# A change to a kernel

A Trainium2 kernel in raw Bass. Each change is traced through the code before it is run; then its result is given, and at the end why.

## The inputs

From the reference program:

~~~python
kernel_name = 'mk_adaln_ffn_d4_seqx_r4_2f38bd'
~~~

The reference program's inputs, by name, type and shape:

~~~text
x: float32 [32, 64, 1024]
cond_128: float32 [32, 128]
fside_S_0: float32 [64]
L0_cond_W0: float32 [128, 128]
L0_cond_b0: float32 [128]
L0_cond_W1: float32 [128, 128]
L0_cond_b1: float32 [128]
L0_cond_W2: float32 [128, 8]
L0_cond_b2: float32 [8]
L0_cond_weight: float32 [8, 64, 64, 1]
L0_cond_bias_k: float32 [8, 64]
L0_ffn_route_w: float32 [8, 1024]
L0_ffn_A: float32 [8, 16, 1024]
L0_ffn_Bw: float32 [8, 1024, 16]
L1_cond_weight: float32 [64, 16, 9]
L1_cond_c_weight: float32 [64, 128]
L1_ffn_weight: float32 [1024, 1024]
L1_ffn_bias: float32 [1024]
L2_cond_weight: float32 [64, 16, 9]
L2_cond_c_weight: float32 [64, 128]
L2_ffn_base_w: float32 [1024, 1024]
L2_ffn_base_b: float32 [1024]
L2_ffn_A: float32 [64, 1024]
L2_ffn_B: float32 [16, 1024, 64]
L2_ffn_router_w: float32 [16, 1024]
L3_cond_W0: float32 [128, 128]
L3_cond_b0: float32 [128]
L3_cond_W1: float32 [128, 128]
L3_cond_b1: float32 [128]
L3_cond_W2: float32 [128, 8]
L3_cond_b2: float32 [8]
L3_cond_weight: float32 [8, 64, 64, 1]
L3_cond_bias_k: float32 [8, 64]
L3_ffn_gate_w: float32 [1024, 8]
L3_ffn_up_w: float32 [1024, 2048]
L3_ffn_down_w: float32 [2048, 1024]
L3_ffn_fc1_w: float32 [1024, 512]
L3_ffn_fc2_w: float32 [512, 1024]
L3_ffn_expert_w: float32 [512, 512]
L3_ffn_ln_gamma: float32 [1024]
L3_ffn_ln_beta: float32 [1024]
~~~

## The kernel

This version passes the check below. Parts that the changes do not touch are left out, as marked.

~~~python
from contextlib import ExitStack
import concourse.bass as bass
from concourse import mybir
F32 = mybir.dt.float32
F32R = mybir.dt.float32r
ALU = mybir.AluOpType
ACT = mybir.ActivationFunctionType
AX = mybir.AxisListType
P = 128
BATCH, CH, D = 32, 64, 1024
NT = BATCH * CH // P
KC = D // P
HALF = D // 2
QC = HALF // P
COND = 128
NK = 8
TAPS, PAD, GROUPS = 9, 4, 4
GI = CH // GROUPS
E0, R0 = 8, 16
# ... lines 20 to 27 left out
PACK = [("cT", BATCH), ("w0_0", P), ("w0_1", P), ("w1_0", P), ("w1_1", P), ("w2_0", NK), ("w2_1", NK), ("b0_0", 1), ("b0_1", 1),
        ("b1_0", 1), ("b1_1", 1), ("cw", 2 * CH)]
KR = BATCH + NK
# ... lines 31 to 50 left out
class Scope:
# ... lines 52 to 57 left out
    def banks(self, name, n):
        return [self.ctx.enter_context(self.nc.psum_tensor(f"{name}{i}", [P, HALF], F32)) for i in range(n)]
# ... lines 60 to 62 left out
    def sems(self, names):
        return [self.semaphore(n) for n in names.split()]
# ... lines 65 to 69 left out
    def clear(self):
        numbers = sorted(sem.num for sem in self.owned)
# ... lines 72 to 93 left out
    both, high, low = tmp[:, 0, 0:2 * n], tmp[:, 1, 0:2 * n], tmp[:, 2, 0:2 * n]
# ... lines 95 to 121 left out
LEAD = 8
SLOTS = LEAD + 1
LAG0 = 5
XS = 4
TURN_AT = {s: LEAD + s - 4 for s in range(4, 4 + NT - LEAD)}
# ... lines 127 to 130 left out
def turning(t):
    return t % 2 if t < LEAD else 0
def first_buffers(nc):
    def at(name, address, shape, dt=F32):
        return place(nc, UPPER, name, address, shape, dt)
    names = {"pack": at("cond_pack", 198592, [P, sum(n for _, n in PACK)]), "rows": at("cond_rows", 201376, [BATCH, 2 * NK + 2 * CH])}
    names["agg"] = at("mix_sums", 128960, [2 * BATCH, CH * CH])
    free = 162336
    for name, shape in (("bk", [KR, P + CH]), ("h0", [P, 2 * BATCH]), ("h1", [P, 2 * BATCH]), ("lg", [BATCH, 2, NK]), ("ex", [BATCH, 2, NK]),
                        ("att", [BATCH, 2, KR]), ("m", [BATCH, 2]), ("z", [BATCH, 2]), ("rz", [BATCH, 2]), ("attT", [KR, 2 * BATCH]),
                        ("ctx12", [BATCH, 2 * CH]), ("bias3", [BATCH, CH]), ("scb", [P, KC]), ("den", [P, KC]), ("quo", [P, KC]),
# ... lines 142 to 150 left out
    names["hp"] = at("h_in", 224096, [P, SLOTS, P + E0])
    names["h"], names["wh"], names["whT"] = at("h_mixed", 190656, [P, P + E0]), at("wh", 191200, [P, P]), at("whT", 191712, [P, P])
    names["small"] = at("l0_small", 192224, [P, 24])
    return names
def phase_first(nc, K, A, SC):
    with ExitStack() as ctx:
        s_ = Scope(nc, ctx)
        buf = first_buffers(nc)
        pack, rows, agg, bk, h0, h1, lg, ex, att, m2, z, rz, attT, ctx12, bias3, scb, den, quo, scb127, tmp, xT, hp, h, wh, whT, small = [
            buf[n] for n in ("pack rows agg bk h0 h1 lg ex att m z rz attT ctx12 bias3 scb den quo scb127 tmp xT hp h wh whT small").split()]
        kern, wa, wb, X, Xs = K["kern"], K["l0_wa"], K["l0_wb"], K["X"] + [buf["X"]], K["Xs"] + [buf["Xs"]]
        x = K["y1T"][:].rearrange("p t k j -> p t (k j)")
        raw = x[:, LEAD:LEAD + KC, :]
        cut, at_ = {}, 0
        for name, n in PACK:
            cut[name] = pack[:, at_:at_ + n]
            at_ += n
# ... lines 168 to 173 stand in the diff
        (pm,) = s_.banks("pmix", 1)
        po = s_.banks("po", 2)
        pv = s_.banks("pv", 2)
        in_mm, mid_mm = (pm, pv[0]), (po[0], po[1])
        (pack_loaded, rows_loaded, kern_loaded, att_zeroed, ident_zeroed, ident_made, ones_made, desc_made, zeroed, edges, ctx_mm, ctx_out,
         mlp, gelus, mlp_step, exps, att_turned, bias_mm, bias0_out, bias3_out, agg_mm, agg_out, suma_mm, suma_out,
         w_step, rounded, turned, taken, scb_turned, scb_out) = s_.sems(
            "pack_loaded rows_loaded kern_loaded att_zeroed ident_zeroed ident_made ones_made desc_made mats_zeroed edges_zeroed ctx_mm "
            "ctx_out mlp_mm gelus mlp_step exps att_turned bias_mm bias0_out bias3_out agg_mm agg_out suma_mm suma_out "
            "w_step w_rounded w_turned w_taken scb_turned scb_out")
# ... lines 184 to 192 stand in the diff
        fc1T = A["fc1T"].rearrange("(l p) h -> p l h", p=P)
        block = s_.block()
        @block.sync
        def _(sp):
# ... lines 197 to 214 stand in the diff
                    sp.wait_ge(x1_made, 2 * (s + 1))
                    sp.dma_start(SC["x1"][s], x[:, s, :]).then_inc(x1_stored[s % 4], 16)
                    for c in SPLIT_AT.get(s, ()):
                        sp.wait_ge(turned, 2 * (c + 1))
                        x_in(LEAD + c)
                t = s if s < AHEAD else s - 1
                if s != AHEAD:
                    sp.wait_ge(x1_stored[t % 4], 16 * (t // 4 + 1))
                    if t >= XS:
                        sp.wait_ge(conv_done, 2 * (t - XS + 1))
                    elif t == XS - 1:
                        sp.wait_ge(h_mm, LEAD)
# ... lines 227 to 229 left out
        def _(pool):
            pool.memset(att[:], 0.0).then_inc(att_zeroed, 1)
            pool.memset(K["ident"][:], 0.0).then_inc(ident_zeroed, 1)
            pool.memset(K["ones"][:], 1.0).then_inc(ones_made, 1)
# ... lines 234 to 239 left out
            pool.wait_ge(ctx_out, 1)
            for i in range(2):
                pool.dma_start(SC["ctx"][i], ctx12[:, i * CH:(i + 1) * CH]).then_inc(stored_ctx, 16)
            pool.wait_ge(bias3_out, 1)
            pool.dma_start(SC["bias3"], bias3[:]).then_inc(stored_bias, 16)
            pool.wait_ge(agg_out, 8)
            for i in range(2):
                pool.dma_start(SC["mats"][i], agg[i * BATCH:(i + 1) * BATCH, :]).then_inc(stored_agg, 16)
            pool.wait_ge(zeroed, 1)
            pool.wait_ge(stored_agg, 32)
            src = SC["mats"][0].rearrange("(t b) (i o) -> b i t o", b=2, i=CH)
            for b in range(2):
                half = slice(b * CH, (b + 1) * CH)
                pool.dma_start(K["mats0"][half, :, half], src[b]).then_inc(mats_loaded, 16)
# ... lines 254 to 256 left out
            pool.wait_ge(h_mm, LEAD + 1)
            pool.dma_start(K["fcA"][:], fc1T[:, :, 0:4 * P]).then_inc(K["fc_loaded"], 16)
            pool.wait_ge(h_mm, LEAD + 3)
            pool.dma_start(K["exp"][:], A["L3_ffn_expert_w"].rearrange("(l p) m -> p l m", p=P)).then_inc(K["fc_loaded"], 16)
            pool.wait_ge(h_mm, NT)
# ... lines 262 to 267 left out
        def _(pe):
            def turn_x(t):
                pe.wait_ge(x_loaded[t % LEAD], 16 * (t // LEAD + 1))
                if t == 0:
                    pe.wait_ge(ident_made, 1)
                if t == LEAD:
                    pe.wait_ge(taken, 2 * KC)
                for i in range(2):
                    if t >= 1:
                        pe.wait_ge(xT_made, 2 * (t - 1) + i + 1)
                    for j in range(4):
                        k = 4 * i + j
                        last = pe.transpose(pt[i][:, j * P:(j + 1) * P], x[:, t, k * P:(k + 1) * P], K["ident"][:])
# ... lines 281 to 289 stand in the diff
                last.then_inc(h_mm, 1)
            def weight(c):
                pe.wait_ge(rounded, c + 1)
                for i in range(2):
                    if c:
                        pe.wait_ge(taken, 2 * (c - 1) + i + 1)
                    else:
                        pe.wait_ge(xT_made, 2 * LEAD)
                    for j in range(4):
                        k = 4 * i + j
                        last = pe.transpose(pt[i][:, j * P:(j + 1) * P], raw[:, c, k * P:(k + 1) * P], K["ident"][:])
                    last.then_inc(turned, 1)
            def turn_scales():
                for c in range(KC):
                    pe.transpose(pv[c // 4][:, (c % 4) * P:(c % 4 + 1) * P], scb127[:, c:c + 1].to_broadcast([P, P]),
                                 K["ident"][:]).then_inc(scb_turned, 1)
            def conv(t, b):
                if b == 0:
                    if t == 0:
                        pe.wait_ge(K["taps_loaded"], 16 * 4)
                        pe.wait_ge(scb_out, 2)
                    pe.wait_ge(X_loaded[t % XS], 16 * KC * (t // XS + 1))
                    pe.wait_ge(Xs_made, 2 * (t + 1))
                if t >= 1:
                    pe.wait_ge(y_made, 2 * (t - 1) + b + 1)
                conv_windows(pe, pv[b][:], K["taps"][0], X[t % XS], Xs[t % XS], b).then_inc(conv_done, 1)
            def early_latent(n):
                if n == 0:
                    pe.wait_ge(K["fc_loaded"], 16 * 4)
                    pe.wait_ge(xT_made, 2 * NT)
                for l in range(NLAT):
                    last = pe.matmul(pt[n][:], K["fcA"][:, l, n * P:(n + 1) * P], K["exp"][:, l, :], start=l == 0, stop=l == NLAT - 1)
                last.then_inc(early_mm, 1)
            pe.wait_ge(pack_loaded, 16)
# ... lines 324 to 365 stand in the diff
                if s < NT:
                    pe.wait_ge(hp_made, s + 1)
                    if s >= 1:
                        pe.wait_ge(route, RS * (s - 1) + 1)
                        pe.wait_ge(whT_made, s)
# ... lines 371 to 376 stand in the diff
                if s in HEAD_AT:
                    head(HEAD_AT[s])
                if s == LAG0 - 2:
                    turn_scales()
                if s in TURN_AT:
                    turn_x(TURN_AT[s])
                for c in SPLIT_AT.get(s, ()):
                    weight(c)
                if 0 <= s - 1 < NT:
# ... lines 386 to 391 stand in the diff
                        pe.matmul(po[i][:], whT[:], wb[:, i * HALF:(i + 1) * HALF], start=True, stop=True).then_inc(o_mm, 1)
                if s < NT:
                    pe.wait_ge(wh_made, s + 1)
                    if s >= 1:
                        pe.wait_ge(whT_made, s)
                    pe.transpose(pm[:, 2 * P:3 * P], wh[:], K["ident"][:]).then_inc(wh_turned, 1)
                if NT <= s < NT + EARLY:
                    early_latent(s - NT)
        @block.scalar
        def _(act):
            def turned_x(t):
                for i in range(2):
                    act.wait_ge(xT_mm, 2 * t + i + 1)
                    if t >= 2 and i == 0:
                        act.wait_ge(h_mm, t if t > LEAD else t - 1)
                    act.copy(xT[turning(t)][:, 4 * i:4 * i + 4, :], pt[i][:].rearrange("k (p o) -> k p o", p=4)).then_inc(xT_made, 1)
            def head_out(t):
                act.wait_ge(h_mm, t + 1)
# ... lines 410 to 444 stand in the diff
                t = s - LAG0 + 1
                if 0 <= t < NT:
                    act.wait_ge(X_loaded[t % XS], 16 * KC * (t // XS + 1))
                    if t >= XS:
                        act.wait_ge(conv_done, 2 * (t - XS + 1))
                    if t == 0:
                        act.wait_ge(edges, 2 * XS)
                    shift_windows(act, Xs[t % XS], X[t % XS], Xs_made)
                if s in TURN_AT:
                    turned_x(TURN_AT[s])
                for c in SPLIT_AT.get(s, ()):
                    for i in range(2):
                        act.wait_ge(turned, 2 * c + i + 1)
                        act.copy(K["cbT"][:, 4 * i:4 * i + 4, c * P:(c + 1) * P],
                                 pt[i][:].rearrange("p (k o) -> p k o", k=4)).then_inc(taken, 1)
                if s < NT:
                    act.wait_ge(wh_turned, s + 1)
                    if s >= 1:
                        act.wait_ge(o_mm, 2 * s)
                    act.copy(whT[:], pm[:, 2 * P:3 * P]).then_inc(whT_made, 1)
                t = {NT - 1: NT - 2, NT + 1: NT - 1}.get(s)
                if t:
                    act.wait_ge(x1_stored[t % 4], 16 * (t // 4 + 1))
                    act.wait_ge(conv_done, 2 * (t - XS + 1))
                    load_windows(act, SC["x1"], t, X[t % XS], X_loaded[t % XS], range(1, KC, 2))
                n = s - NT - 1
                if 0 <= n < EARLY:
                    act.wait_ge(early_mm, n + 1)
                    act.wait_ge(m_mm, NT)
                    act.copy(K["g_out"][:, n, :], pt[n][:]).then_inc(early_out, 1)
# ... lines 475 to 478 left out
        def _(dve):
# ... lines 480 to 490 left out
            def weight_round(c):
                dve.tensor_scalar(raw[:, c, :], raw[:, c, :], quo[:, c:c + 1], ROUND, ALU.mult, ALU.add).then_inc(w_step, 1)
                dve.wait_ge(w_step, W0 + QUOTS + c + 2)
                dve.tensor_scalar(raw[:, c, :], raw[:, c, :], ROUND, None, ALU.subtract).then_inc(rounded, 1)
            def conv_out(t, b):
                dve.wait_ge(conv_done, 2 * t + b + 1)
# ... lines 497 to 499 left out
                dve.tensor_tensor(K["y1T"][:, t, :, b * CH:(b + 1) * CH], pv[b][:].rearrange("k (p c) -> k p c", p=KC),
# ... lines 501 to 508 left out
            dve.tensor_tensor(ctx12[:], pv[1][0:BATCH, 0:2 * CH], fside, ALU.add).then_inc(ctx_out, 1)
            dve.wait_ge(mlp, 6)
            dve.tensor_tensor(lg[:].rearrange("b i k -> b (i k)"), pm[0:BATCH, 0:2 * NK], b2, ALU.add).then_inc(mlp_step, 1)
            dve.wait_ge(mlp_step, 1)
            dve.tensor_reduce(m2[:].unsqueeze(2), lg[:], AX.X, ALU.max).then_inc(mlp_step, 1)
            dve.wait_ge(mlp_step, 2)
            dve.tensor_tensor(lg[:], lg[:], m2[:].unsqueeze(2).to_broadcast([BATCH, 2, NK]), ALU.subtract).then_inc(mlp_step, 1)
            dve.wait_ge(exps, 1)
            dve.tensor_reduce(z[:].unsqueeze(2), ex[:], AX.X, ALU.add).then_inc(mlp_step, 1)
            dve.wait_ge(mlp_step, 4)
            dve.reciprocal(rz[:], z[:]).then_inc(mlp_step, 1)
            dve.wait_ge(mlp_step, 5)
            dve.wait_ge(att_zeroed, 1)
# ... lines 522 to 527 stand in the diff
                dve.tensor_copy(K["bias0"][half, :], pm[half, 0:BATCH].rearrange("o (t b) -> o b t", b=2)[:, b]).then_inc(bias0_out, 1)
            dve.tensor_copy(bias3[:], pm[0:BATCH, 2 * CH:3 * CH]).then_inc(bias3_out, 1)
            edge(Xs[XS - 1])
# ... lines 531 to 540 stand in the diff
                t = s - LAG0
                if t >= 0:
                    conv_out(t, 0)
                if s < NT:
                    at = RS * s
                    dve.wait_ge(m_mm, s + 1)
                    dve.scalar_tensor_tensor(out=h[:], in0=K["sumA"][:], scalar=K["bias0"][:, s:s + 1], in1=pm[:, 0:P + E0],
                                             op0=ALU.mult, op1=ALU.add).then_inc(route, 1)
                    dve.wait_ge(route, at + 1)
                    logits = h[:, P:P + E0]
                    dve.tensor_reduce(m, logits, AX.X, ALU.max).then_inc(route, 1)
                    dve.wait_ge(route, at + 2)
                    dve.scalar_tensor_tensor(out=key, in0=logits, scalar=m, in1=K["desc"][:, E2 - E0:E2], op0=ALU.is_ge,
                                             op1=ALU.mult).then_inc(route, 1)
                    dve.wait_ge(route, at + 3)
                    dve.tensor_reduce(kmax, key, AX.X, ALU.max).then_inc(route, 1)
                    dve.wait_ge(route, at + 4)
                    dve.tensor_scalar(gain, key, kmax, m, ALU.is_equal, ALU.mult).then_inc(route, 1)
                    dve.wait_ge(route, at + 5)
                    if s >= 1:
# ... lines 561 to 566 stand in the diff
                    conv_out(t, 1)
                    dve.wait_ge(y_made, 2 * (t + 1))
                    dve.tensor_reduce(K["top"][:, t, :].unsqueeze(2), K["y1T"][:, t, :, :], AX.X, ALU.max,
                                      apply_absolute_value=True).then_inc(topped, 1)
                if s == LAG0 - 1:
                    dve.wait_ge(scb_turned, KC)
                    for i in range(2):
                        dve.tensor_copy(K["scb_row"][:, i * HALF:(i + 1) * HALF], pv[i][:]).then_inc(scb_out, 1)
                if 0 <= s - 1 < NT:
                    slot = x[:, s - 1, :]
                    for i in range(2):
                        dve.wait_ge(o_mm, 2 * (s - 1) + i + 1)
                        half = slice(i * HALF, (i + 1) * HALF)
                        dve.tensor_tensor(slot[:, half], po[i][:], slot[:, half], ALU.add).then_inc(x1_made, 1)
            dve.wait_ge(topped, NT)
            dve.wait_ge(scb_out, 2)
def conv_windows(pe, out, taps, x, xs, b):
    rows = out.rearrange("k (p c) -> k p c", p=KC)
    for g in range(GROUPS):
        cols = rows[:, :, g * GI:(g + 1) * GI]
        pe.matmul(cols, x[:, b * GROUPS + g, :], taps[0][:, g, :], start=True, stop=False)
        last = pe.matmul(cols, xs[:, b * GROUPS + g, :], taps[1][:, g, :], start=False, stop=True)
    return last
def load_windows(sp, dram, t, dst, sem, parts=range(KC)):
    view = dram.rearrange("t (n c) (p k) -> t p c n k", n=2 * GROUPS, p=KC)
    for p in parts:
        sp.dma_start(dst[p * GI:(p + 1) * GI, :, :], view[t, p]).then_inc(sem, 16)
def shift_windows(act, xs, x, sem):
    act.copy(xs[0:CH, :, 0:P - 1], x[0:CH, :, 1:P]).then_inc(sem, 1)
    act.copy(xs[CH:P, :, 1:P], x[CH:P, :, 0:P - 1]).then_inc(sem, 1)
# ... lines 597 to 611 left out
def l0_buffers(s_):
# ... lines 613 to 617 left out
    names["l0_wb"] = s_.sb("l0_wb", [P, D])
    names["taps0"] = [s_.sb(f"taps0{i}", [P, GROUPS, P]) for i in range(2)]
    names["bias0"], names["sumA"] = s_.sb("bias0", [P, NT]), s_.sb("sumA", [P, P + E0])
    s_.sb("l0_locals", [P, SMALL - NT - P - E0 + 4 * D + D])
    names["l0_wa"] = s_.sb("l0_wa", [P, KC, P + E0])
# ... lines 623 to 632 left out
def l1_buffers(s_):
# ... lines 634 to 646 left out
    names["pf"], names["pv"] = s_.banks("pf", 2), s_.banks("pw", 2)
    return names
def phase_l1(nc, K, A, SC, s_, buf, ahead):
    y, X, Xs = K["y1T"], K["X"], K["Xs"]
    base_hi, base_lo = K["l2_base"]
    x1, x2, bias, y2, stage, mag, peak, row, tmp, pf, pv, pt, pb, pg = [buf[n] for n in (
        "x1 x2 bias y2 stage mag peak row tmp pf pv pt pb pg").split()]
# ... lines 654 to 658 left out
    (bias_loaded, base_loaded, kept, mag_made, peaked, turned, quoted, spread, scaled, rounded, z_hi, z_lo, f_mm, xb, x2_part, x2_made,
     Xs_made, conv_done, y2_made, base_rounded, base_rest, g_mm, g_out) = s_.sems(
# ... lines 661 to 672 left out
    def shift_tile(act, t):
        act.wait_ge(X_loaded[t % 3], 16 * KC * (t // 3 + 1))
        if t >= 3:
            act.wait_ge(conv_done, 2 * (t - 2))
        shift_windows(act, Xs[t % 3], X[t % 3], Xs_made)
    def conv_half(pe, t, b):
        if b == 0:
            pe.wait_ge(X_loaded[t % 3], 16 * KC * (t // 3 + 1))
            pe.wait_ge(Xs_made, 2 * (t + 1))
        if t >= 1:
            pe.wait_ge(y2_made, 2 * (t - 1) + b + 1)
        conv_windows(pe, pv[b][:], K["taps"][1], X[t % 3], Xs[t % 3], b).then_inc(conv_done, 1)
# ... lines 685 to 687 left out
    def conv_out_half(dve, t, b):
        dve.wait_ge(conv_done, 2 * t + b + 1)
# ... lines 690 to 693 left out
        dve.tensor_tensor(y2[:, t % 2, :, b * CH:(b + 1) * CH], pv[b][:].rearrange("k (p c) -> k p c", p=KC),
# ... lines 695 to 698 left out
    def sync(sp):
        sp.dma_start(bias[:], A["L1_ffn_bias"].partition_broadcast(P)).then_inc(bias_loaded, 16)
# ... lines 701 to 706 left out
        def windows_in(t):
            sp.wait_ge(x2_stored[t % 2], 16 * (t // 2 + 1))
            if t >= 3:
                sp.wait_ge(conv_done, 2 * (t - 2))
            load_windows(sp, SC["x2"], t, X[t % 3], X_loaded[t % 3])
        for s in range(NT):
# ... lines 713 to 715 left out
            if 0 <= t < KC:
                if t:
                    sp.wait_ge(base_rest, t)
                sp.dma_start(stage[:], A["l2_base"][:, t, :]).then_inc(base_loaded, 16)
# ... lines 720 to 729 left out
    def gpsimd(pool):
        ahead["tables"](pool)
# ... lines 732 to 745 left out
    def scalar(act):
        def high(t):
# ... lines 748 to 750 left out
            act.copy(z[t][0][:], y[:, t, :, :]).then_inc(z_hi, 1)
# ... lines 752 to 759 left out
        def latent_out(n):
            act.wait_ge(g_mm, n + 1 - EARLY)
            act.wait_ge(g_stored[n % 2], 16 * (n // 2))
            act.copy(gout[:, n % 2, :], pg[n % 2][:]).then_inc(g_out, 1)
# ... lines 764 to 780 left out
        for s in range(2, NT):
# ... lines 782 to 801 left out
            if 0 <= k < KC:
                act.wait_ge(base_loaded, 16 * (k + 1))
                act.wait_ge(z_lo, k + 1)
                act.copy(base_hi[:, k, :], stage[:]).then_inc(base_rounded, 1)
# ... lines 806 to 814 left out
    def vector(dve):
# ... lines 816 to 859 left out
        def scaled_out(t, h):
            half = slice(h * HALF, (h + 1) * HALF)
# ... lines 862 to 869 left out
        def residual(t, h):
            half = slice(h * HALF, (h + 1) * HALF)
# ... lines 872 to 948 left out
    def tensor(pe):
# ... lines 950 to 965 left out
        def product(t, h):
            if t >= 1:
                pe.wait_ge(x2_part, 2 * (t - 1) + h + 1)
            for k in range(KC):
                last = split_product(pe, pf[h][:], [v[:, k, :] for v in z[t]],
                                     [K["cbT"][:, k, h * HALF:(h + 1) * HALF]], k == 0, k == KC - 1)
# ... lines 972 to 1029 left out
    return dict(sync=sync, gpsimd=gpsimd, scalar=scalar, vector=vector, tensor=tensor, conv=conv, conv_out=conv_out,
                shift_tile=shift_tile, store_y2=store_y2, turned=turned, peaked=peaked, scaled=scaled, conv_done=conv_done,
                y2_made=y2_made, y2_stored=y2_stored, x2_stored=x2_stored, x2_made=x2_made, x2_part=x2_part, base_rest=base_rest, f_mm=f_mm, y2=y2)
def l2_buffers(nc, s_):
# ... lines 1034 to 1072 left out
    names["rT"] = [both(f"pair_rT{i}", (LAST, TABLES)[i], [P, HALF], 4 * HALF) for i in range(2)]
# ... lines 1074 to 1080 left out
    names["ea"], names["tr"], names["po"] = s_.banks("l2_ea", 2), s_.banks("l2_tr", 2), s_.banks("l2_po", 4)
# ... lines 1082 to 1095 left out
def l3_buffers(nc, s_):
# ... lines 1097 to 1103 left out
    names["x3b"], names["act_f"] = at("l3_x3b", slot(0), [P, 2, D]), at("hidden", slot(5), [P, 2, HALF])
# ... lines 1105 to 1114 left out
    names["pu"] = s_.ctx.enter_context(nc.psum_tensor("pu", [P, 4 * HALF], F32))
    names["pd"] = [s_.banks(f"pd{v}_", 2) for v in range(2)]
    return names
def phase_l2(nc, K, A, SC, s_, buf, first, prior):
    B, B_raw, y2s, y2, war, blank, lg, below, every, pos, expert_of, ids, G, Gd, res, brow, brow_raw, bias_tmp, val, taken, pick = [buf[n] for n in (
        "B B_raw y2s y2 war blank lg below every pos expert_of ids G Gd res brow brow_raw bias_tmp val taken pick").split()]
    half_tmp, rT, eo, x3, d, mats, bias3, y3, y3h, y, y_raw, ea, tr, po = [buf[n] for n in (
        "half_tmp rT eo x3 d mats bias3 y3 y3h y y_raw ea tr po").split()]
# ... lines 1123 to 1129 left out
    po = [po[0:2], po[2:4]]
    out_banks = [ea, po[1]]
    py = [ea, tr]
# ... lines 1133 to 1137 left out
    (war_loaded, tables_step, blank_stored, r_mm, routed_out, y2_hi, y2_lo, base_mm, x3p_made, bias_zeroed, bias_loaded, bias_hi, bias_lo,
     ones_cut, gate_hi, gate_lo, ids_made, route, exps, rank_mm, val_stored, B_top, B_half, B_rest) = s_.sems(
        "l2_war_loaded route_tables blank_stored router_mm router_out y2_hi y2_lo base_mm x3_base l2_bias_zeroed l2_bias_loaded l2_bias_hi "
        "l2_bias_lo ones_cut gate_hi gate_lo pair_ids route_step exp_done rank_mm pairs_stored l2_B_top l2_B_half l2_B_rest")
    (row_ids, twice, tr_mm, r_hi, r_lo, eo_mm, eo_act, eo_dve, mats_zeroed, d_first, x3_made, y_mm, y3_made, y3_hi, y3_lo) = s_.sems(
        "row_ids pair_twice pair_turned rT_hi rT_lo expert_mm expert_out_act expert_out_dve mats3_zeroed delta_first x3_made y3_mm y3_made "
        "y3_hi y3_lo")
    def chunk(c):
        return slice(c * HALF, (c + 1) * HALF)
    def rows_of(g):
        return min(4, NEXP - 4 * g)
    def load_war(act):
        act.dma_start(war[:], A["l2_war"]).then_inc(war_loaded, 16)
# ... lines 1151 to 1153 left out
    def first_y2_high(act):
        for c in range(2):
            act.wait_ge(y_loaded[c], 16)
            act.copy(y2s[0][:, chunk(c)], y2[:, chunk(c)]).then_inc(y2_hi, 1)
# ... lines 1158 to 1180 left out
    def router_out(act, t):
# ... lines 1182 to 1186 left out
        act.copy(lg[:, t, :], ea[t % 2][:, R2:R2 + E2]).then_inc(routed_out, 1)
        act.copy(res[:, t, :], ea[t % 2][:, 0:R2]).then_inc(routed_out, 1)
    def all_expert_rows(eng):
        for b, sem in enumerate(eo_stored):
            eng.wait_ge(sem, 16 * len(range(b, NEXP, 4)))
# ... lines 1192 to 1195 left out
    def sync(sp):
# ... lines 1197 to 1209 left out
        def B_in(q):
            sp.dma_start(B_raw[:, 2 * q:2 * q + 2, :], A["l2_B"][:, 2 * q:2 * q + 2, :]).then_inc(B_loaded[q // 2], 16)
# ... lines 1212 to 1224 left out
        sp.wait_ge(prior["conv_done"], 2 * (NT - 2))
        for row in (brow_raw[0:1, :], brow_raw[BR - 1:BR, :], bias_tmp[BR - 1:BR, :]):
            sp.dma_start(row, A["L2_ffn_base_b"].partition_broadcast(1)).then_inc(bias_loaded, 16)
# ... lines 1228 to 1243 left out
        sp.wait_ge(prior["conv_done"], 2 * (NT - 1))
# ... lines 1245 to 1299 left out
    def gpsimd(pool):
        pool.wait_ge(prior["base_rest"], KC)
        pool.memset(brow_raw[:], 0.0).then_inc(bias_zeroed, 1)
        pool.wait_ge(prior["conv_done"], 2 * NT)
# ... lines 1304 to 1336 left out
    def scalar(act):
        def y2_high(t, c):
            act.wait_ge(y_loaded[c], 16 * (t + 1))
            act.wait_ge(base_mm, 2 * (t - 1) + c + 1)
            act.copy(y2s[0][:, chunk(c)], y2[:, chunk(c)]).then_inc(y2_hi, 1)
        def B_split(e):
# ... lines 1343 to 1348 left out
            act.copy(half_tmp[R2:P, :], B_raw[R2:P, e, :]).then_inc(B_half, 1)
            act.copy(B[0:R2, e, :], B_raw[0:R2, e, :]).then_inc(B_top, 1)
        def pair_rows_twice(g):
# ... lines 1352 to 1355 left out
            act.copy(Gd[:, g % 2, 0:n, :, :], G[:, g % 3, 0:n, 0:R2].unsqueeze(2).to_broadcast([P, n, 2, R2])).then_inc(twice, 1)
        def r_high(g):
# ... lines 1358 to 1361 left out
            act.copy(rT[g % 2][0][:, 0:n], tr[g % 2][:, 0:n]).then_inc(r_hi, 1)
        def expert_out(i):
# ... lines 1364 to 1366 left out
            act.copy(eo[i % 4][:, 0:HALF], out_banks[i % 2][0][:]).then_inc(eo_act, 1)
# ... lines 1368 to 1375 left out
        act.wait_ge(K["l2_loaded"], 16)
        act.copy(K["gate_s"][:, :, 0, :], K["gate"][:]).then_inc(gate_hi, 1)
        act.copy(K["ones_r"][:], K["ones"][:]).then_inc(ones_cut, 1)
# ... lines 1379 to 1382 left out
        act.copy(brow[:], brow_raw[:]).then_inc(bias_hi, 1)
# ... lines 1384 to 1389 left out
        act.activation(ex[:], ex[:], ACT.Exp).then_inc(exps, 1)
        act.wait_ge(route, 11)
        act.activation(e2[:], e2[:], ACT.Exp).then_inc(exps, 1)
# ... lines 1393 to 1416 left out
        for s in range(9):
# ... lines 1418 to 1420 left out
            for t in mixed_tiles(s):
                act.wait_ge(y3_made, 2 * (t + 1))
                if t < NT // 2:
# ... lines 1424 to 1427 left out
                    act.copy(y[0][:, :, cols], y_raw[:, :, cols]).then_inc(y3_hi, 1)
                else:
                    if NT // 2 + 2 <= t < NT - 2:
                        act.wait_ge(y3_stored[t % 2], 32 * ((t - NT // 2) // 2))
                    act.copy(y3h[y3_slot(t)][:], y3[y3_slot(t)][:]).then_inc(y3_hi, 1)
# ... lines 1433 to 1440 left out
    def vector(dve):
# ... lines 1442 to 1444 left out
        def base_out(t):
# ... lines 1446 to 1449 left out
            for h in range(2):
                dve.tensor_tensor(x3[t][:, chunk(h)], po[t % 2][h][:], x3[t][:, chunk(h)], ALU.add).then_inc(x3p_made, 1)
# ... lines 1452 to 1454 left out
        def spread(small):
            return small.unsqueeze(2).to_broadcast([P, NT, E2])
# ... lines 1457 to 1549 left out
        def expert_out(i):
# ... lines 1551 to 1553 left out
            dve.tensor_copy(eo[i % 4][:, HALF:D], out_banks[i % 2][1][:]).then_inc(eo_dve, 1)
# ... lines 1555 to 1642 left out
    def tensor(pe):
        def base_part(t, k, h):
            return split_product(pe, po[t % 2][h][:], [v[:, k * P:(k + 1) * P] for v in y2s],
# ... lines 1646 to 1659 left out
        def base_bias(t):
# ... lines 1661 to 1663 left out
            for h in range(2):
                last = pe.matmul(po[t % 2][h][:], K["ones_r"][0:BR, :], brow[:, chunk(h)], start=False, stop=True)
# ... lines 1666 to 1692 left out
        def expert_tile(i):
# ... lines 1694 to 1700 left out
            for h in range(2):
                for part in range(2):
                    last = pe.matmul(out_banks[i % 2][h][:], rT[g % 2][part][:, n * P:(n + 1) * P],
                                     B[:].rearrange("p e o -> p (e o)")[:, bass.ds(at + h * HALF, HALF)], start=part == 0, stop=part == 1)
# ... lines 1705 to 1756 left out
    return dict(sync=sync, gpsimd=gpsimd, scalar=scalar, vector=vector, tensor=tensor, y_ready=y_ready, y3_stored=y3_stored,
                x3b_stored=x3b_stored, x3p_made=x3p_made, y3_made=y3_made,
                ahead=dict(war=load_war, y2_load=load_first_y2, y2_high=first_y2_high, y2_low=first_y2_low, tables=make_tables,
# ... lines 1760 to 1765 left out
def phase_l3(nc, K, A, SC, out, s_, buf, prior):
    HT = NT // 2
    TOK = HT * P
    NB = TOK // HALF
# ... lines 1770 to 1776 left out
    pu = [pu_all[:, q * HALF:(q + 1) * HALF] for q in range(2 * NB)]
# ... lines 1778 to 1780 left out
    up_hi, up_lo, dn_hi, dn_lo, up_mm, relu, squared, h_hi, h_lo, dn_mm, added = s_.sems(
        "up_hi up_lo down_hi down_lo up_mm relu squared hid_hi hid_lo down_mm added")
    g_mm, gT_made, g_turned, g_out, topped, g_summed = s_.sems(
        "gate_mm gateT_made gate_turned gate_out gate_topped gate_summed")
    gamma_loaded, eps_set, centred, ssq_made, rooted, inverted, weighed, out_made = s_.sems(
# ... lines 1786 to 1788 left out
    def first_raw(sp, i):
        sp.dma_start(raw[i][:], tile_of(A["up"], i)).then_inc(up_loaded[i], 16)
    def mixed_stored(eng):
        for sem in x3b_stored:
            eng.wait_ge(sem, 16 * NT // 4)
        for sem in y3_stored:
            eng.wait_ge(sem, 32 * NT // 4)
    def first_up_hi(act, i):
        act.wait_ge(up_loaded[i], 16)
        act.copy(up[i][0][:], raw[i][:]).then_inc(up_hi, 1)
# ... lines 1799 to 1820 left out
    def sync(sp):
        for stored in K["g_stored"]:
            sp.wait_ge(stored, 16 * KC // 2)
        def pair(g, j, u, lat, asked=False):
            ups, downs, c = (SC["g2"], A["fc2"], 2 * j - NINT) if lat else (A["up"], A["down"], 2 * j)
# ... lines 1826 to 1831 left out
        for half in range(2):
            for r in range(2):
                pair(NPAIR * half + r, r, r, False, asked=half == 0 and r == 0)
            if half == 0:
                sp.wait_ge(y3_stored[1], 32 * NT // 4)
                sp.dma_start(gamma[:], A["L3_ffn_ln_gamma"].partition_broadcast(P)).then_inc(gamma_loaded, 16)
# ... lines 1838 to 1842 left out
    def gpsimd(pool):
        def load_y(g):
            for sem in y3_stored:
                pool.wait_ge(sem, 32 * NT // 4)
            for n in range(NB):
                pool.wait_ge(up_mm, Q * (g + 1) - NB + 1 + n)
                for part in range(2):
                    cols = slice(n * HALF, (n + 1) * HALF)
                    pool.dma_start(y[part][:, :, cols], SC["y3"][part][:, :, cols]).then_inc(y_loaded[n], 16)
        def add_beta(half):
            for sem in x3b_stored:
                pool.wait_ge(sem, 16 * NT // 4)
            for T in range(HT * half, HT * (half + 1)):
                pool.dma_start(tile_of(SC["x3b"], T), A["L3_ffn_ln_beta"].partition_broadcast(P), accum_op=ALU.add).then_inc(beta_added[half], 16)
        def body(g, u, use, half, front, back, lat=False, lat_back=False, first=False, end=False):
# ... lines 1858 to 1872 left out
    def scalar(act):
        def up_part(g, i):
            act.wait_ge(up_loaded[i], 16 * (g + 1))
            act.wait_ge(up_mm, Q * g + (ORDER.index(NB * i + NB - 1 if i else 1) + 1 if isinstance(g, int) and g == 1 else NB * (i + 1)))
            act.copy(up[i][0][:], raw[i][:]).then_inc(up_hi, 1)
        def dn_part(u, use, i):
            act.wait_ge(dn_loaded[u][i], 16 * use)
            act.copy(dn[u][i][0][:], raw[i][:]).then_inc(dn_hi, 1)
# ... lines 1881 to 1896 left out
        def body(g, u, use, half, front, back, lat=False, lat_back=False, first=False, end=False):
# ... lines 1898 to 1910 left out
            def turn_gate(n):
# ... lines 1912 to 1914 left out
                act.copy(gT[:, n * HALF:(n + 1) * HALF], pd[n][0][0:2 * EG, :]).then_inc(gT_made, 1)
# ... lines 1916 to 1918 left out
            for k, q in enumerate(ORDER if opening else range(Q)):
                i, cols = q // NB, slice((q % NB) * HALF, (q % NB + 1) * HALF)
# ... lines 1921 to 1925 left out
                if lat:
                    act.copy(hid[u][0][:, i, cols], pu[q]).then_inc(h_hi, 1)
                else:
# ... lines 1929 to 1934 left out
                    act.copy(hid[u][0][:, i, cols], act_f[:, k % 2, :]).then_inc(h_hi, 1)
# ... lines 1936 to 1944 left out
    def vector(dve):
# ... lines 1946 to 1949 left out
        def add(g, t, half, lat_back, first, end):
            dve.wait_ge(dn_mm, HT * g + 2 * (t + 1) if end else HT * (g + 1) + t + 1)
            T = HT * half + t
            for h in range(2):
                part, bank = acc[:, t, h * HALF:(h + 1) * HALF], pd[t % 2][h][:]
# ... lines 1955 to 1991 left out
        def body(g, u, use, half, front, back, lat=False, lat_back=False, first=False, end=False):
# ... lines 1993 to 2010 left out
            for k, q in enumerate(ORDER if opening else range(Q)):
                if front:
                    i, cols = q // NB, slice((q % NB) * HALF, (q % NB + 1) * HALF)
# ... lines 2014 to 2026 left out
    def tensor(pe):
# ... lines 2028 to 2032 left out
        def upward(g, q, half):
# ... lines 2034 to 2037 left out
            for k in range(KC):
                last = split_product(pe, pu[q], [w[:, k * P:(k + 1) * P] for w in up[i]],
                                     [v[:, k, n * HALF:(n + 1) * HALF] for v in y], k == 0, k == KC - 1)
            last.then_inc(up_mm, 1)
        def downward(g, u, t):
# ... lines 2043 to 2047 left out
            for h in range(2):
                for i in range(2):
                    last = split_product(pe, pd[t % 2][h][:], [w[:, i, t * P:(t + 1) * P] for w in hid[v]],
                                         [w[:, h * HALF:(h + 1) * HALF] for w in dn[v][i]], i == 0, i == 1)
            last.then_inc(dn_mm, 1)
        def downward_both(g, t):
# ... lines 2054 to 2060 left out
            for h in range(2):
                for n in range(4):
                    v, i = n // 2, n % 2
                    last = split_product(pe, pd[t % 2][h][:], [w[:, i, t * P:(t + 1) * P] for w in hid[v]],
                                         [w[:, h * HALF:(h + 1) * HALF] for w in dn[v][i]], n == 0, n == 3)
            last.then_inc(dn_mm, 2)
        def body(g, u, use, half, front, back, lat=False, lat_back=False, first=False, end=False):
# ... lines 2068 to 2070 left out
            def gate_block(n):
                y_there(pe, n, half)
                for k in range(KC):
                    cols = slice(n * HALF, (n + 1) * HALF)
# ... lines 2075 to 2118 left out
def build(nc, A, out):
    SC = {}
    for name, shape in (("bias3", (BATCH, CH)), ("g", (NLAT, P, KC, P)), ("x1", (NT, P, D)), ("x2", (NT, P, D)),
                        ("y2T", (NT, P, D)), ("x3b", (NT, P, D))):
        SC[name] = nc.dram_tensor("scratch_" + name, shape, F32).ap()
    SC["ctx"] = [nc.dram_tensor(f"scratch_ctx{i}", (BATCH, CH), F32).ap() for i in range(2)]
    SC["mats"] = [nc.dram_tensor(f"scratch_mats{i}", (BATCH, CH * CH), F32).ap() for i in range(2)]
    SC["y3"] = [nc.dram_tensor(f"scratch_y3_{part}", (P, KC, NT // 2 * P), F32).ap() for part in ("hi", "lo")]
    SC["pairs"] = nc.dram_tensor("scratch_pairs", ((NEXP + 1) * P, RW), F32).ap()
    SC["eo"] = nc.dram_tensor("scratch_expert_out", (PAIRS, D), F32).ap()
    SC["g2"] = SC["g"].rearrange("c p k j -> c p (k j)")
    with ExitStack() as ctx:
        s = Scope(nc, ctx)
        K = dict(ident=s.sb("ident", [P, P]))
        with ExitStack() as shared:
            K["ones"] = Scope(nc, shared).sb("ones", [P, P])
        K["ones_r"], K["desc"], K["gate"] = s.sb("ones_r", [P, P], F32R), s.sb("desc", [P, E2]), s.sb("gate", [P, KC, EG])
        K["gate_s"] = s.sb("gate_pair", [P, KC, 2, EG], F32R)
        with ExitStack() as shared:
# ... lines 2138 to 2144 stand in the diff
        K["setup_stored"] = s.sems("ctx_stored bias3_stored agg_stored setup_kept mats0_loaded")
        with ExitStack() as shared:
            K["kern"] = Scope(nc, shared).sb("mix_kernels", [KR, CH * CH])
        with ExitStack() as shared:
            K.update(persistent_buffers(Scope(nc, shared)))
        with ExitStack() as shared:
            K.update(l0_buffers(Scope(nc, shared)))
# ... lines 2152 to 2158 stand in the diff
        z_one = [place(nc, UPPER, f"z_one_{part}", 194496 + 4 * D * i, [P, KC, P], F32R) for i, part in enumerate(("hi", "lo"))]
        with ExitStack() as both:
            s23 = Scope(nc, both)
            with ExitStack() as shared:
                buf1 = l1_buffers(Scope(nc, shared)) | {"z_one": z_one}
            with ExitStack() as shared:
                buf2 = l2_buffers(nc, Scope(nc, shared))
            buf3 = l3_buffers(nc, s23) | low3
            K["y"], K["y_raw"] = buf2["y"], buf2["y_raw"]
            first, prior = {}, {}
            two = phase_l2(nc, K, A, SC, s23, buf2, first, prior)
            three = phase_l3(nc, K, A, SC, out, s23, buf3, two)
            first.update(three["first"])
            prior.update(phase_l1(nc, K, A, SC, s23, buf1, two["ahead"]))
# ... lines 2173 to 2201 left out
def lay_out(i):
# ... lines 2203 to 2221 left out
    a["cond_rows"] = c(np.tile(np.concatenate([b2, fside])[None, :], (BATCH, 1)))
    bk = [np.asarray(i[f"L{L}_cond_bias_k"]) for L in "03"]
    kern = [np.asarray(i[f"L{L}_cond_weight"])[..., 0].transpose(0, 2, 1).reshape(NK, CH * CH) for L in "03"]
    a["bias_k"] = np.zeros((KR, P + CH), np.float32)
    a["bias_k"][0:NK, 0:P] = np.concatenate([bk[0], bk[0]], axis=1)
    a["bias_k"][BATCH:KR, P:] = bk[1]
    a["mix_kernels"] = np.zeros((KR, CH * CH), np.float32)
    a["mix_kernels"][0:NK], a["mix_kernels"][BATCH:KR] = kern
# ... lines 2230 to 2241 left out
    wa = np.concatenate([np.asarray(i["L0_ffn_A"]).reshape(E0 * R0, D), np.asarray(i["L0_ffn_route_w"])])
    a["l0_wa"] = chunks(feat(wa).T)
    a["l0_wb"] = c(feat(np.asarray(i["L0_ffn_Bw"]).transpose(0, 2, 1))).reshape(P, D)
# ... lines 2245 to 2256 left out
def kernel(**inputs):
# ... lines 2258 to 2268 left out
    return np.asarray(result).reshape(BATCH, CH, KC, P).transpose(0, 1, 3, 2).reshape(BATCH, CH, D)
~~~

## The check

Each version is built for the chip and then run in the instruction-level simulator with its race detector on. The run must end, and the outputs must be finite and agree with the reference within bounds. A version can fail by a data race, a semaphore race, a deadlock, NaN or inf, wrong values, a read of memory that it has not written, or a refusal by the build. The simulator fills memory that was never written with NaN and refuses most reads of bytes that still belong to an earlier tile.

## Change 1, to the kernel above

~~~diff
--- before.py
+++ after.py
@@ -168,6 +168,7 @@
         b2, fside = rows[:, 0:2 * NK], rows[:, 2 * NK:2 * NK + 2 * CH]
         bk0, bk3 = bk[:, 0:P], bk[:, P:P + CH]
         m, kmax = small[:, 0:1], small[:, 1:2]
+        tables = small[:, 2:4]
         key, gain = small[:, 8:16], small[:, 16:24]
         pt = s_.banks("pt", 2)
         (ph,) = s_.banks("ph", 1)
@@ -184,9 +185,9 @@
         stored_ctx, stored_bias, stored_agg, kept, mats_loaded = K["setup_stored"]
         w_loaded, x_loaded = s_.slot_sems("w_loaded", 4), s_.slot_sems("x_loaded", LEAD)
         x1_stored, X_loaded = s_.slot_sems("x1_stored", 4), s_.slot_sems("X_loaded", XS)
-        (xT_mm, xT_made, h_mm, hp_made, m_mm, route, wh_made, wh_turned, whT_made, o_mm, x1_made, Xs_made, conv_done,
+        (xT_mm, xT_made, h_mm, hp_made, m_mm, tabled, route, wh_made, wh_turned, whT_made, o_mm, x1_made, Xs_made, conv_done,
          y_made, topped, early_mm, early_out) = s_.sems(
-            "xT_mm xT_made h_mm hp_made m_mm route_step wh_made wh_turned whT_made o_mm x1_made Xs_made conv_done "
+            "xT_mm xT_made h_mm hp_made m_mm tabled route_step wh_made wh_turned whT_made o_mm x1_made Xs_made conv_done "
             "y1_made y1_topped early_mm early_out")
         RS = 6
         W0 = KC + 1
@@ -197,18 +198,17 @@
             def x_in(t):
                 sp.dma_start(x[:, t, :], A["x"][t]).then_inc(x_loaded[t % LEAD], 16)
             sp.dma_start(pack[:], A["cond_pack"]).then_inc(pack_loaded, 16)
+            x_in(0)
             sp.dma_start(rows[:], A["cond_rows"]).then_inc(rows_loaded, 16)
-            x_in(0)
+            x_in(1)
             sp.dma_start(bk[:], A["bias_k"]).then_inc(kern_loaded, 16)
             sp.dma_start(kern[:], A["mix_kernels"]).then_inc(kern_loaded, 16)
-            for t in range(1, 4):
+            for t in range(2, LEAD):
                 x_in(t)
             for c in range(4):
                 sp.dma_start(raw[:, 2 * c:2 * c + 2, :],
                              A["L1_ffn_weight"][2 * c * P:2 * (c + 1) * P, :].rearrange("(c p) d -> p c d", p=P)).then_inc(w_loaded[c], 16)
-            for t in range(4, LEAD):
-                x_in(t)
-            for dst, src, sem in K["kept_loads"][2:]:
+            for dst, src, sem in K["kept_loads"][1:]:
                 sp.dma_start(dst, src).then_inc(sem, 16)
             for s in range(NT + 1):
                 if s < NT:
@@ -281,9 +281,7 @@
                     last.then_inc(xT_mm, 1)
             def head(t):
                 pe.wait_ge(xT_made, 2 * (t + 1))
-                if t == 0:
-                    pe.wait_ge(K["l0_loaded"], 32)
-                else:
+                if t:
                     pe.wait_ge(hp_made, t)
                 for k in range(KC):
                     last = pe.matmul(ph[:, 0:P + E0], xT[turning(t)][:, k, :], wa[:, k, :], start=k == 0, stop=k == KC - 1)
@@ -324,42 +322,42 @@
             for i in range(2):
                 pe.matmul(in_mm[i][:, 0:BATCH], cut[f"w0_{i}"], cut["cT"], start=True, stop=True).then_inc(mlp, 1)
             pe.matmul(pv[1][0:BATCH, 0:2 * CH], cut["cT"], cut["cw"], start=True, stop=True).then_inc(ctx_mm, 1)
-            turn_x(0)
             for i in range(2):
                 pe.wait_ge(gelus, i + 1)
                 pe.matmul(mid_mm[i][:, 0:BATCH], cut[f"w1_{i}"], h0[:, i * BATCH:(i + 1) * BATCH],
                           start=True, stop=True).then_inc(mlp, 1)
-            head(0)
+            turn_x(0)
             for i in range(2):
                 pe.wait_ge(gelus, 2 + i + 1)
                 pe.matmul(pm[0:BATCH, i * NK:(i + 1) * NK], h1[:, i * BATCH:(i + 1) * BATCH],
                           cut[f"w2_{i}"], start=True, stop=True).then_inc(mlp, 1)
-            turn_x(1)
-            head(1)
-            turn_x(2)
+            pe.wait_ge(ones_made, 1)
+            pe.wait_ge(K["wa_loaded"], 16)
+            for k in range(KC):
+                last = pe.matmul(pv[1][:, 2 * P:3 * P + E0], K["ones"][:], wa[:, k, :], start=k == 0, stop=k == KC - 1)
+            last.then_inc(suma_mm, 1)
             pe.wait_ge(mlp_step, 7)
             for i in range(2):
                 pe.transpose(pv[0][0:KR, i * BATCH:(i + 1) * BATCH], att[:, i, :], K["ident"][0:BATCH, 0:BATCH]).then_inc(mlp, 1)
-            head(2)
+            turn_x(1)
             pe.wait_ge(att_turned, 1)
             pe.wait_ge(kern_loaded, 32)
             pe.matmul(pm[:, 0:BATCH], bk0, attT[:, 0:BATCH], start=True, stop=True).then_inc(bias_mm, 1)
             pe.matmul(pm[0:BATCH, 2 * CH:3 * CH], attT[:, BATCH:], bk3, start=True, stop=True).then_inc(bias_mm, 1)
-            turn_x(3)
-            for c in range(8):
-                if c >= 2:
-                    pe.wait_ge(agg_out, c - 1)
-                pe.matmul(po[c % 2][0:2 * BATCH, :], attT[:], kern[:, c * HALF:(c + 1) * HALF], start=True, stop=True).then_inc(agg_mm, 1)
-            for t in range(3, LEAD):
-                if t + 1 < LEAD:
-                    turn_x(t + 1)
+            for n in range(4):
+                for c in (2 * n, 2 * n + 1):
+                    if c >= 2:
+                        pe.wait_ge(agg_out, c - 1)
+                    pe.matmul(po[c % 2][0:2 * BATCH, :], attT[:], kern[:, c * HALF:(c + 1) * HALF], start=True,
+                              stop=True).then_inc(agg_mm, 1)
+                if n % 2 == 0:
+                    head(n // 2)
+                else:
+                    turn_x(2 + n // 2)
+            for t in range(2, LEAD):
                 head(t)
-            pe.wait_ge(ones_made, 1)
-            pe.wait_ge(bias0_out, 2)
-            pe.wait_ge(bias3_out, 1)
-            for k in range(KC):
-                last = pe.matmul(pm[:, 0:P + E0], K["ones"][:], wa[:, k, :], start=k == 0, stop=k == KC - 1)
-            last.then_inc(suma_mm, 1)
+                if t + 2 < LEAD:
+                    turn_x(t + 2)
             for s in range(NT + LAG0):
                 if s >= LAG0:
                     conv(s - LAG0, 0)
@@ -371,6 +369,8 @@
                     else:
                         pe.wait_ge(mats_loaded, 32)
                         pe.wait_ge(suma_out, 1)
+                        pe.wait_ge(bias0_out, 2)
+                        pe.wait_ge(bias3_out, 1)
                     pe.matmul(pm[:, 0:P + E0], K["mats0"][:, s, :], hp[:, s % SLOTS, :], start=True, stop=True).then_inc(m_mm, 1)
                 if s >= LAG0:
                     conv(s - LAG0, 1)
@@ -386,6 +386,7 @@
                     pe.wait_ge(whT_made, s)
                     if s == 1:
                         pe.wait_ge(agg_out, 8)
+                        pe.wait_ge(K["wb_loaded"], 16)
                     for i in range(2):
                         if s >= 2:
                             pe.wait_ge(x1_made, 2 * (s - 2) + i + 1)
@@ -410,35 +411,38 @@
                 if t >= SLOTS:
                     act.wait_ge(m_mm, t - SLOTS + 1)
                 act.copy(hp[:, t % SLOTS, :], ph[:, 0:P + E0]).then_inc(hp_made, 1)
-            for dst, src, sem in K["kept_loads"][:2]:
+            for dst, src, sem in K["kept_loads"][:1]:
                 act.dma_start(dst, src).then_inc(sem, 16)
+            act.wait_ge(ones_made, 1)
+            act.activation(tables[:, 0:1], K["ones"][:, 0:1], ACT.Gelu).then_inc(tabled, 1)
             act.wait_ge(pack_loaded, 16)
             for i in range(2):
                 act.wait_ge(mlp, i + 1)
                 act.activation(h0[:, i * BATCH:(i + 1) * BATCH], in_mm[i][:, 0:BATCH], ACT.Gelu,
                                bias=cut[f"b0_{i}"]).then_inc(gelus, 1)
-            turned_x(0)
             for i in range(2):
                 act.wait_ge(mlp, 2 + i + 1)
                 act.activation(h1[:, i * BATCH:(i + 1) * BATCH], mid_mm[i][:, 0:BATCH], ACT.Gelu,
                                bias=cut[f"b1_{i}"]).then_inc(gelus, 1)
-            head_out(0)
+            act.activation(tables[:, 1:2], K["ones"][:, 0:1], ACT.Exp).then_inc(tabled, 1)
+            turned_x(0)
             act.wait_ge(mlp_step, 3)
             act.activation(ex[:], lg[:], ACT.Exp).then_inc(exps, 1)
-            turned_x(1)
-            head_out(1)
-            turned_x(2)
             act.wait_ge(mlp, 8)
             act.copy(attT[:], pv[0][0:KR, 0:2 * BATCH]).then_inc(att_turned, 1)
-            head_out(2)
-            turned_x(3)
-            for c in range(8):
-                act.wait_ge(agg_mm, c + 1)
-                act.copy(agg[:, c * HALF:(c + 1) * HALF], po[c % 2][0:2 * BATCH, :]).then_inc(agg_out, 1)
-            for t in range(3, LEAD):
-                if t + 1 < LEAD:
-                    turned_x(t + 1)
+            turned_x(1)
+            for n in range(4):
+                for c in (2 * n, 2 * n + 1):
+                    act.wait_ge(agg_mm, c + 1)
+                    act.copy(agg[:, c * HALF:(c + 1) * HALF], po[c % 2][0:2 * BATCH, :]).then_inc(agg_out, 1)
+                if n % 2 == 0:
+                    head_out(n // 2)
+                else:
+                    turned_x(2 + n // 2)
+            for t in range(2, LEAD):
                 head_out(t)
+                if t + 2 < LEAD:
+                    turned_x(t + 2)
             for s in range(NT + LAG0 - 1):
                 if s in HEAD_AT:
                     head_out(HEAD_AT[s])
@@ -522,6 +526,8 @@
             for i in range(2):
                 dve.tensor_tensor(att[:, i, i * BATCH:i * BATCH + NK], ex[:, i, :], rz[:, i:i + 1].to_broadcast([BATCH, NK]),
                                   ALU.mult).then_inc(mlp_step, 1)
+            dve.wait_ge(suma_mm, 1)
+            dve.tensor_copy(K["sumA"][:], pv[1][:, 2 * P:3 * P + E0]).then_inc(suma_out, 1)
             dve.wait_ge(bias_mm, 2)
             for b in range(2):
                 half = slice(b * CH, (b + 1) * CH)
@@ -531,10 +537,8 @@
             for c in range(KC):
                 weight_top(c)
             weight_scales()
-            for c in range(KC):
+            for c in range(KC - 2):
                 weight_round(c)
-            dve.wait_ge(suma_mm, 1)
-            dve.tensor_copy(K["sumA"][:], pm[:, 0:P + E0]).then_inc(suma_out, 1)
             dve.wait_ge(desc_made, E2)
             dve.wait_ge(suma_out, 1)
             for s in range(NT + LAG0):
@@ -561,6 +565,8 @@
                         dve.wait_ge(wh_turned, s)
                     dve.tensor_tensor(wh[:].rearrange("p (e r) -> p e r", e=E0), h[:, 0:P].rearrange("p (e r) -> p e r", e=E0),
                                       gain.unsqueeze(2).to_broadcast([P, E0, R0]), ALU.mult).then_inc(wh_made, 1)
+                if s < 2:
+                    weight_round(KC - 2 + s)
                     dve.wait_ge(wh_made, s + 1)
                     dve.sem_inc(route, 1)
                 if t >= 0:
@@ -2138,7 +2144,7 @@
             K["y1T"] = Scope(nc, shared).sb("y1T", [P, NT, KC, P])
         low3 = l3_low_buffers(nc)
         K["l2_base"] = s.split("l2_base", [P, KC, D])
-        K["taps_loaded"], K["l0_loaded"], K["l2_loaded"] = s.sems("taps_loaded l0_weights_loaded l2_weights_loaded")
+        K["taps_loaded"], K["wa_loaded"], K["wb_loaded"], K["l2_loaded"] = s.sems("taps_loaded l0_wa_loaded l0_wb_loaded l2_weights_loaded")
         K["x3b_loaded"] = s.slot_sems("x3b_loaded")
         K["g_stored"] = s.slot_sems("g_stored")
         K["out_stored"], K["fc_loaded"] = s.sems("out_stored fc_loaded")
@@ -2152,7 +2158,7 @@
         with ExitStack() as shared:
             K.update(latent_buffers(Scope(nc, shared)))
         K["taps"], K["ctx"] = [K["taps0"], K["taps1"]], [K["ctx1"], K["ctx2"]]
-        K["kept_loads"] = [(K["l0_wa"][:], A["l0_wa"], K["l0_loaded"]), (K["l0_wb"][:], A["l0_wb"], K["l0_loaded"])]
+        K["kept_loads"] = [(K["l0_wa"][:], A["l0_wa"], K["wa_loaded"]), (K["l0_wb"][:], A["l0_wb"], K["wb_loaded"])]
         K["kept_loads"] += [(K["taps"][c][i][:], A["taps"][c, i], K["taps_loaded"]) for c in range(2) for i in range(2)]
         K["kept_loads"] += [(K["gate"][:], A["gate"], K["l2_loaded"])]
         phase_first(nc, K, A, SC)
~~~

### Trace

1. Hunks in order.
 - `tables = small[:, 2:4]`: a new view of `l0_small`.
 - New semaphore `tabled`.
 - sync: `x_in(0..7)` moves ahead of the weight loads, and `kept_loads[1:]` now goes on sync.
 - `head`: the wait on `l0_loaded` is dropped.
 - PE prologue: turns and heads are reordered. sumA moves from `pm[:, 0:P + E0]` to `pv[1][:, 2 * P:3 * P + E0]` and sits before the `mlp_step` 7 wait.
 - PE loop, s = 0: gains `bias0_out` and `bias3_out` waits. At s == 1 it gains `wb_loaded`.
 - ACT: one kept load, two dummy activations, reordered turns and heads.
 - DVE: the sumA copy moves before `bias_mm`. The prologue rounds only `KC - 2` chunks.
 - DVE loop: `if s < 2: weight_round(KC - 2 + s)` is inserted in the routing block.
 - build: `l0_loaded` splits into `wa_loaded` and `wb_loaded`.

2. `tables`. The view covers columns 2 and 3. `m, kmax` hold 0 and 1, `key` 8 to 15, `gain` 16 to 23, so no column is shared. The input `K["ones"][:, 0:1]` is written by `pool.memset(K["ones"][:], 1.0).then_inc(ones_made, 1)`, and ACT runs `act.wait_ge(ones_made, 1)` first. The output is SBUF fp32 [128, 1], legal for ScalarE. Nothing printed reads `tables`. Closed.

3. Semaphore name list. `tabled` stands after `m_mm` in both the tuple and the string, so the unpacking stays aligned. `tabled` is incremented twice and no printed line waits on it.

4. Loads. `wa` is issued by ACT with `wa_loaded`, `wb` by sync with `wb_loaded`, one DMA of 16 each. PE waits `wa_loaded` 16 before the sumA matmuls, and every `head` follows in PE order, so the dropped wait in `head` is covered. `wb` is first read at s = 1 under `pe.wait_ge(K["wb_loaded"], 16)`. The taps are still four loads, matching `taps_loaded` 64. Closed.

5. Prologue: does the new order of turns and heads block?
 - PE: turn 0, w2, sumA, att transposes, turn 1, biases, agg 0 and 1, head 0, agg 2 and 3, turn 2, agg 4 and 5, head 1, agg 6 and 7, turn 3, then head 2, turn 4, up to head 7.
 - ACT takes the same order: turned 0, exp, attT, turned 1, agg 0 and 1, head_out 0, and so on.
 - `turned_x(2)` waits `h_mm` >= 1, met by head 0. `turned_x(3)` waits 2, met by head 1. `turned_x(4)` waits 3, met by head 2, which PE issues first.
 - `head(2)` waits `xT_made` 6 and `hp_made` 2, from turned 2 and head_out 1, both earlier on ACT.
 - `turn_x(1)` waits `xT_made` 1 and 2, from turned 0, which waits on PE's turn 0 only.
 - The agg waits are c - 1 for c >= 2 and come from ACT copies that precede in the matching order.
 No cycle appears here.

6. sumA in `pv[1]`. Columns 256 to 391 fit the 512-column bank. The accumulation starts with `start=k == 0`. The Trainium skill's PSUM page says that this clears bits over the bank and leaves other data. `ctx_mm` put finished data in columns 0 to 127 of partitions 0 to 31, so that data survives.
 Can DVE's `ctx12` read of `pv[1][0:BATCH, 0:2 * CH]` overlap the sumA writes? PE waits for `gelus` 4, `ones_made` and `wa_loaded`, none of which DVE's `ctx12` raises; `mlp_step` 7 is waited for after sumA. No printed wait on `ctx_out` stands before it. The bytes are disjoint, but bank and quadrant 0 are shared, and the PSUM page names bank × quadrant as the collision unit. The collision is possible if `rows` lands late or DVE is held up; it depends on timing, and the wait just before the `ctx12` line is left out. This stays an open, schedule-dependent exposure.

7. sumA downstream. DVE waits `suma_mm` 1 before its copy, and the loop entry has `dve.wait_ge(suma_out, 1)`. The next printed writer of `pv[1]` is `turn_scales()` at s = LAG0 - 2 = 3, after PE waited `suma_out` at s = 0. `pm` at s = 0 is guarded by the moved `bias0_out` 2 and `bias3_out` 1. Closed.

8. Rounding chunks 6 and 7. `weight_round(c)` waits `w_step` >= `W0 + QUOTS + c + 2`. Its increments remain one per chunk in rising c, so the count still agrees. PE's `weight(c)` waits `rounded` c + 1. `turn_x(8)` at s = 4 waits `taken` 16, so the splits are due by s = 3, while chunks 6 and 7 are rounded at DVE steps 0 and 1. Up to the rounding, those DVE steps wait on PE for `m_mm` 1 and 2 and `wh_turned` 1, which do not need a later weight. The table of splits is left out, but nothing here closes a loop.

9. Indentation of the inserted block. Before the change, the routing step ended inside `if s < NT:` with `dve.wait_ge(wh_made, s + 1)` and `dve.sem_inc(route, 1)`. After it the text reads:
 `if s < 2:` / `weight_round(KC - 2 + s)` / `dve.wait_ge(wh_made, s + 1)` / `dve.sem_inc(route, 1)`.
 The new `if` stands at the level of `if s < NT:`, so the last two lines now belong to `if s < 2:`. Does the `route` count still reach `RS * s` each step, with `RS = 6`?
 - Within `if s < NT`, `route` is raised by h, max m, key, kmax and gain: five. The sixth is the `sem_inc`.
 - s = 0: at = 0, waits 1 to 5, ends at 6.
 - s = 1: at = 6, waits 7 to 11, ends at 12.
 - s = 2: at = 12, waits 13 to 17 met; the sixth is skipped, ends at 17.
 - s = 3: at = 18. `h` raises `route` to 18, then `dve.wait_ge(route, at + 1)` asks for 19.
 Every printed increment of `route` is on DVE in this block, and the next one is behind that wait. DVE stops with 18 against 19.

10. Is s = 3 reached? NT = 32 * 64 / 128 = 16, so yes. DVE at s = 3 waits `m_mm` 4. PE at s = 3 waits `hp_made` 4, `route` 6 * 2 + 1 = 13 (met at 17) and `whT_made` 3, which follows from the third `wh_made`. So the fourth mix is issued and DVE goes into the wait.
 Does the missing `wh_made` wait at s = 2 cause a race first? The next write of `h` at s = 3 follows `m_mm` 4, which follows `whT_made` 3, `wh_turned` 3 and `wh_made` 3. So the read of `h` is complete, and no race arises there.

11. Consequence. With DVE stopped, `wh_made` stays at 3. PE's step 3 waits `wh_made` 4 before its transpose, ACT waits `wh_turned` 4, and sync waits `x1_made` for later tiles. All queues stop.

12. Weighing. The stall at s = 3 is certain on every schedule: 18 against 19. The `pv[1]` bank overlap of step 6 comes earlier in time but is only possible, with disjoint bytes and a favourable usual order. The forecast is a deadlock on DVE in the fourth routing step.

Verdict before the run: it deadlocks (chance of passing: 2 in 100).

### Result

The version failed with a data race.

~~~text
PsumBankConflict: PSUM bank conflict (core 0): PE WRITE(pv1) and the earlier DVE READ(pv1) both use PSUM bank 7, partitions 0-31, and nothing orders them: the earlier instruction is DVE instruction #7 and engine PE is only synchronized with DVE instructions through #0.
Prior Instruction I-1646 : DVE TensorTensor wait:S[ctx_mm]>=1 out=[dt.float32@set_ctx12_set:[[128, 32], [1, 128]]] in=[dt.float32@pv1_set:[[512, 32], [1, 128]], dt.float32@cond_rows_set+16:[[144, 32], [1, 128]]] op=AluOpType.add  update:S[ctx_out]++1
Current Instruction I-349 :  PE Matmult wait:S[l0_wa_loaded]>=16 out=[dt.float32@pv1_set+256:[[512, 128], [1, 136]]] in=[dt.float32@l0_wa_set:[[1088, 128], [1, 136]], dt.float32@ones_set:[[128, 128], [1, 128]]] start_tensor_calc=True stop_tensor_calc=False tile_size=(128, 128) tile_position=(0, 0) 
~~~

## Trying a fix

Step 6 found the reported bank conflict, and step 9 a later deadlock. I-349 is the first sumA matmul, writing pv1 from column 256; I-1646 is the `ctx12` add, DVE instruction #7. PE needs `ctx_out` 1, while the routing tail must return to `if s < NT:`.

~~~diff
--- before.py
+++ after.py
@@ -333,4 +333,5 @@
                           cut[f"w2_{i}"], start=True, stop=True).then_inc(mlp, 1)
             pe.wait_ge(ones_made, 1)
+            pe.wait_ge(ctx_out, 1)
             pe.wait_ge(K["wa_loaded"], 16)
             for k in range(KC):
@@ -566,6 +567,6 @@
                     dve.tensor_tensor(wh[:].rearrange("p (e r) -> p e r", e=E0), h[:, 0:P].rearrange("p (e r) -> p e r", e=E0),
                                       gain.unsqueeze(2).to_broadcast([P, E0, R0]), ALU.mult).then_inc(wh_made, 1)
-                if s < 2:
-                    weight_round(KC - 2 + s)
+                    if s < 2:
+                        weight_round(KC - 2 + s)
                     dve.wait_ge(wh_made, s + 1)
                     dve.sem_inc(route, 1)
~~~

The `ctx_out` wait orders the `ctx12` read before all sumA writes, and `ctx12` needs only the earlier context product and loads, so no cycle is likely. With the nested `if`, `route` gains six in every routed step and chunks 6 and 7 are still rounded at steps 0 and 1. The remaining risk is in the left-out split table and buffer addresses, or in a race hidden by the early stop. Chance of passing: 88 in 100.

The patched version passed the check.

The run confirms that the two edits together satisfy the check; the patched version was not run on a chip. The patch cures the bank conflict. The nested `if` was not tested alone, so the stall is proven by counting only. What `ctx12` needs was partly a guess, since the waits before it are left out. Given up is the overlap of sumA with that read.

## Why change 1 failed

The deciding rule is in the message, and the Trainium skill's PSUM page states the same one: two engines on one bank × 32-partition quadrant must be ordered, even at disjoint columns.

A run on a chip could go wrong: the page says an overlapping TensorE write and VectorE read raise `PSUM_COLLISION` and can corrupt the read. Whether they overlap in a given run depends on timing.

Before the change sumA went to `pm`, after waits on `bias0_out` and `bias3_out`, which follow the `ctx12` add on DVE.

The trace in hindsight. Step 6 found the very pair, then called it "possible" and "schedule-dependent"; step 12 ranked it below the stall. The check has a race detector, which asks whether anything orders the two accesses, so missing order was enough, and the prologue precedes s = 3. The first printed PE wait that follows `ctx12` on DVE is the one on `mlp_step` 7, and in the changed lines it stands after sumA, too late to order the pair. Step 7's closing covers the later writer only, not the earlier reader.

Step 9's arithmetic, 18 against 19, follows from the indentation in the diff. The run stopped earlier, so no run showed the stall. The patched version nests `if s < 2:` under `if s < NT:`, which returns the `wh_made` wait and the `sem_inc` to every routed step.

To carry over. When a matmul output is moved into a PSUM bank that another engine reads or writes, check that something orders the two accesses wherever they share a bank and quadrant, even at disjoint columns. Under a race detector an unordered pair counts as a failure, so rank it by where it stands in the program, not by how likely the overlap is.
